# A change to a kernel

A Trainium2 kernel in raw Bass. Each change is traced through the code before it is run; then its result is given, and at the end why.

## The inputs

From the reference program:

~~~python
kernel_name = 'mk_adj_resnorm_d1_adj_512_d124f0'
_drawn_inputs = setup_inputs
def setup_inputs(seed: int = 0):
    np.random.seed(seed)
    _w = jnp.asarray
    def _rec_inputs():
        import jax
        import jax.numpy as jnp
        _gk = jax.random.key(seed)
        x = -0.0005963 + 1.001 * jax.random.normal(jax.random.fold_in(_gk, 1), (3327, 512), jnp.float32)
        _w = (1.0 + jnp.arange(3327, dtype=jnp.float32)) ** -0.5
        _w = _w / _w.mean()
        _pij = jnp.clip(0.00480914 * _w[:, None] * _w[None, :], 0.0, 1.0)
        _a = jax.random.uniform(jax.random.fold_in(_gk, 2), (3327, 3327)) < _pij
        _af = _a.astype(jnp.float32)
        adj = _af
        return x, adj
    x, adj = _rec_inputs()
    def _L0_gnn_setup():
        import jax, jax.numpy as jnp
        import numpy as np
        N = 6144
        D_IN = 512
        D_OUT = 512
        DENSITY = 0.005
        key = jax.random.key(seed)
        ks = jax.random.split(key, 12)
        x = jax.random.normal(ks[0], (N, D_IN), dtype=jnp.float32)
        adj_a = (jax.random.uniform(ks[1], (N, N)) < DENSITY).astype(jnp.float32)
        adj_b = (jax.random.uniform(ks[2], (N, N)) < DENSITY).astype(jnp.float32)
        W_sa = jax.random.normal(ks[3], (D_IN, D_OUT), dtype=jnp.float32) * (1.414 / np.sqrt(D_IN + D_OUT))
        a_sa = jax.random.normal(ks[4], (1, 2 * D_OUT), dtype=jnp.float32) * (1.414 / np.sqrt(1 + 2 * D_OUT))
        stdv = 1.0 / np.sqrt(D_OUT)
        W_gcnb = jax.random.uniform(ks[5], (D_IN, D_OUT), minval=-stdv, maxval=stdv, dtype=jnp.float32)
        b_gcnb = jax.random.uniform(ks[6], (D_OUT,), minval=-stdv, maxval=stdv, dtype=jnp.float32)
        s = 1.0 / np.sqrt(2 * D_IN)
        Wa = jax.random.uniform(ks[7], (1, 2 * D_IN), minval=-s, maxval=s, dtype=jnp.float32)
        ba = jax.random.uniform(ks[8], (1,), minval=-s, maxval=s, dtype=jnp.float32)
        Wb = jax.random.uniform(ks[9], (1, 2 * D_IN), minval=-s, maxval=s, dtype=jnp.float32)
        bb = jax.random.uniform(ks[10], (1,), minval=-s, maxval=s, dtype=jnp.float32)
        return {'x': x, 'adj_a': adj_a, 'adj_b': adj_b, 'W_sa': W_sa, 'a_sa': a_sa, 'W_gcnb': W_gcnb, 'b_gcnb': b_gcnb, 'Wa': Wa, 'ba': ba, 'Wb': Wb, 'bb': bb}
    _L0_gnn_all = _L0_gnn_setup()
    _L0_gnn_in = {k: v for k, v in _L0_gnn_all.items() if k in ('W_sa', 'a_sa', 'W_gcnb', 'b_gcnb', 'Wa', 'ba', 'Wb', 'bb', )}
    del _L0_gnn_all
    return {
        "x": x,
        "adj": adj,
        "L0_gnn_W_sa": _L0_gnn_in["W_sa"],
        "L0_gnn_a_sa": _L0_gnn_in["a_sa"],
        "L0_gnn_W_gcnb": _L0_gnn_in["W_gcnb"],
        "L0_gnn_b_gcnb": _L0_gnn_in["b_gcnb"],
        "L0_gnn_Wa": _L0_gnn_in["Wa"],
        "L0_gnn_ba": _L0_gnn_in["ba"],
        "L0_gnn_Wb": _L0_gnn_in["Wb"],
        "L0_gnn_bb": _L0_gnn_in["bb"],
    }
def setup_inputs(seed=0):
    import zlib
    import numpy as np
    out = dict(_drawn_inputs(seed))
    spreads = {}
    factors = {'L0_gnn_a_sa': 3.283, 'L0_gnn_b_gcnb': 21.63, 'L0_gnn_Wa': 3.196}
    for name, (base, spread) in spreads.items():
        noise = np.random.default_rng([zlib.crc32(name.encode()), seed]).standard_normal(out[name].shape)
        drawn = base * np.exp(spread * noise) if base else spread * noise
        out[name] = jnp.asarray(drawn.astype(out[name].dtype))
    for name, factor in factors.items():
        out[name] = (out[name] * factor).astype(out[name].dtype)
    return out
~~~

## The kernel

This version passes the check below. Parts that the changes do not touch are left out, as marked.

~~~python
from contextlib import ExitStack
import concourse.bass as bass
from concourse import mybir
ALU = mybir.AluOpType
ACT = mybir.ActivationFunctionType
AX_X = mybir.AxisListType.X
F32 = mybir.dt.float32
F32R = mybir.dt.float32r
BF16 = mybir.dt.bfloat16
P = 128
SLOPE = 0.01
EPS_ATTN = 1e-5
EPS_NORM = 1e-5
RING = 3
E_RING = 2
STAGES = 4
def chunks_of(tiles):
# ... lines 18 to 30 stand in the diff
            return ctx.enter_context(nc.sbuf_tensor(name, shape, dt))
        def psum(name, shape):
            return ctx.enter_context(nc.psum_tensor(name, shape, F32))
        def sem(name):
            return ctx.enter_context(nc.semaphore(name))
        x_hi = sb("x_hi", [P, TILES, D], F32R)
        x_lo = sb("x_lo", [P, TILES, D], F32R)
        w_hi = sb("w_hi", [P, 2, KT, D], F32R)
        w_lo = sb("w_lo", [P, 2, KT, D], F32R)
        width = [CHUNKS[s][1] for s in range(RING)]
        adj = [sb(f"adj{s}", [P, width[s], P]) for s in range(RING)]
        adj_r = [sb(f"adj_r{s}", [P, width[s], P], F32R) for s in range(RING)]
        e_hi = [sb(f"e_hi{s}", [P, width[s], P], F32R) for s in range(RING)]
        e_lo = [sb(f"e_lo{s}", [P, width[s], P], F32R) for s in range(RING)]
        e_raw = [sb(f"e_raw{s}", [P, max(width), P]) for s in range(E_RING)]
        esum = sb("esum", [P, 2, NC, P])
        zt_hi = sb("zt_hi", [P, 2, D], F32R)
        zt_lo = sb("zt_lo", [P, 2, D], F32R)
        work = sb("work", [P, STAGES, D])
        stage = [work[:, n, :] for n in range(STAGES)]
# ... lines 51 to 60 stand in the diff
        ones = sb("ones", [P, P])
        diag = sb("diag", [P, P])
# ... lines 63 to 75 stand in the diff
        factor = sb("factor", [P, 8])
        scratch = sb("scratch", [P, 16])
        norm = sb("norm", [P, 2, 2])
        z1 = [psum(f"z1_{n}", [P, D]) for n in range(2)]
        z2 = [psum(f"z2_{n}", [P, D]) for n in range(2)]
        zt = [psum(f"zt_{n}", [P, D]) for n in range(2)]
        proj = psum("proj", [P, D])
        misc = psum("misc", [P, D])
        l_psum = misc[:, 0:P]
        den_psum = misc[:, P:P + 1]
        staged = [sem(f"staged{n}") for n in range(STAGES)]
        vectors = sem("vectors")
        a_loaded = sem("a_loaded")
        bias_loaded = sem("bias_loaded")
        adj_loaded = [sem(f"adj_loaded{s}") for s in range(RING)]
# ... lines 91 to 97 stand in the diff
        cols_held = sem("cols_held")
        row_joined, row_dots, diag_ready = sem("row_joined"), sem("row_dots"), sem("diag_ready")
# ... lines 100 to 107 stand in the diff
        y_steps, stats_ready = sem("y_steps"), sem("stats_ready")
        factor_ready, moment_steps, norm_ready, y_ready = (sem(n) for n in ("factor_ready", "moment_steps",
                                                                            "norm_ready", "y_ready"))
        block = ctx.enter_context(nc.Block())
# ... lines 112 to 125 stand in the diff
            return isinstance(t, int) and t == LAST
        def has_older(t):
            return not isinstance(t, int) or t >= 2
        def x_rows(t):
            if isinstance(t, int):
                return x_hi[:, t, :].bitcast(F32), x_lo[:, t, :].bitcast(F32)
            return tuple(v[:, bass.ds(t, 1), :].rearrange("p o d -> p (o d)").bitcast(F32) for v in (x_hi, x_lo))
        @block.sync
# ... lines 134 to 182 stand in the diff
                sp.wait_ge(stored[n], 16 * TILES // 2)
        @block.gpsimd
        def _(pool):
            nc.gpsimd.memset(ident[:, :], 0.0).then_inc(ident_zero, 1)
            pool.wait_ge(ident_zero, 1)
            nc.gpsimd.affine_select(out=ident[:, :], in_=ident[:, :], compare_op=ALU.not_equal, fill=1.0, base=0,
                                    pattern=[[-1, P]], channel_multiplier=1).then_inc(ident_ready, 1)
            nc.gpsimd.memset(ones[:, :], 1.0).then_inc(ones_ready, 1)
            for n, value in enumerate((0.5, 1.0 / D, 0.25, EPS_NORM, -0.5, 1.5, 1.0)):
# ... lines 192 to 198 stand in the diff
                                        ALU.subtract).then_inc(w_lo_ready, 1)
            for m in range(2):
                for k in range(KT):
                    split_w(k, m)
            def moments(t, parity):
                s, m = stats[:, parity, :], scratch
                pool.wait_ge(stats_ready, t + 1)
                steps = [
                    (m[:, 0:2], s[:, 1:3], s[:, 4:6], ALU.add),
                    (m[:, 2:3], s[:, 1:2], s[:, 4:5], ALU.subtract),
                    (m[:, 3:4], m[:, 2:3], m[:, 2:3], ALU.mult),
                    (m[:, 4:6], m[:, 0:2], factor[:, 0:2], ALU.mult),
                    (m[:, 6:7], m[:, 3:4], factor[:, 2:3], ALU.mult),
                    (m[:, 7:8], m[:, 5:6], m[:, 6:7], ALU.add),
                    (m[:, 8:9], m[:, 7:8], factor[:, 3:4], ALU.add),
                    (m[:, 9:10], m[:, 8:9], factor[:, 4:5], ALU.pow),
                    (m[:, 10:11], m[:, 9:10], m[:, 9:10], ALU.mult),
                    (m[:, 11:12], m[:, 10:11], m[:, 8:9], ALU.mult),
                    (m[:, 12:13], m[:, 11:12], factor[:, 4:5], ALU.mult),
                    (m[:, 13:14], m[:, 12:13], factor[:, 5:6], ALU.add),
                    (norm[:, parity, 1:2], m[:, 13:14], m[:, 9:10], ALU.mult),
                    (norm[:, parity, 0:1], m[:, 4:5], factor[:, 6:7], ALU.mult),
                ]
                for n, (dst, a, b, op) in enumerate(steps):
                    if n:
                        pool.wait_ge(moment_steps, t * (len(steps) - 1) + n)
# ... lines 225 to 238 stand in the diff
                j, n = CHUNKS[c]
                e = e_raw[c % E_RING]
# ... lines 241 to 247 stand in the diff
                                                bias=r_col[:, j + k:j + k + 1])
                ins.then_inc(relu_done, 1)
                act.wait_ge(relu_done, t * NC + (c + 1))
                for k in range(n):
                    ins = nc.scalar.activation(e[:, k, :], e[:, k, :], ACT.Exp, scale=SLOPE - 1.0,
# ... lines 253 to 261 stand in the diff
                for g in range(2):
                    nc.scalar.activation(denom[:, parity, g:g + 1], gate_z[:, g:g + 1], ACT.Exp, scale=-1.0,
# ... lines 264 to 331 stand in the diff
                since(pe, denoms, t)
                for c in range(NC):
# ... lines 334 to 403 stand in the diff
                    nc.vector.tensor_tensor(x_lo[:, jt, :], stage[item % STAGES], x_hi[:, jt, :].bitcast(F32),
# ... lines 405 to 411 stand in the diff
                dve.wait_ge(row_joined, t + 1)
                dot(x_row[:, :], v_l[:, :], 1.0, 0.0, row_cols[:, parity, 2:3], row_dots, t * 3)
                for g in range(2):
                    dot(x_row[:, :], w_gate[:, g, 1, :], -1.0, gate_bias[:, g:g + 1], row_cols[:, parity, g:g + 1],
                        row_dots, t * 3 + (g + 1))
                since(dve, l_spread, t)
                dve.wait_ge(row_dots, t * 3 + 3)
                nc.vector.tensor_scalar(diag[:, :], ident[:, :], row_cols[:, parity, 2:3], None, ALU.mult) \
                    .then_inc(diag_ready, 1)
            def hold_cols(t, parity):
                nc.vector.tensor_copy(held_cols[:, :], row_cols[:, parity, :]).then_inc(cols_held, 1)
            def l_copy(t, parity):
                dve.wait_ge(l_spread, t + 1)
                nc.vector.tensor_copy(l_row[:, parity, :], l_psum).then_inc(l_ready, 1)
            def parts(t, parity, c):
                n = CHUNKS[c][1]
                s = c % RING
# ... lines 429 to 439 stand in the diff
                    .then_inc(e_lo_ready, 1)
                if c == 0:
                    since(dve, den_ready, t - 1)
# ... lines 443 to 483 stand in the diff
                dve.wait_ge(tanh_ready, t + 1)
                nc.vector.scalar_tensor_tensor(y[parity], y[parity], 0.5, lo, ALU.mult, ALU.add).then_inc(y_steps, 1)
                dve.wait_ge(y_steps, t * 2 + 1)
                nc.vector.scalar_tensor_tensor(y[parity], y[parity], 0.5, hi, ALU.add, ALU.add).then_inc(y_steps, 1)
                dve.wait_ge(y_steps, t * 2 + 2)
                nc.vector.bn_stats(stats[:, parity, :], y[parity]).then_inc(stats_ready, 1)
            def normalise(t, parity):
# ... lines 491 to 509 stand in the diff
                        if has_older(t):
                            add_bias(t - 2, parity)
# ... lines 512 to 536 stand in the diff
def kernel(x, adj, L0_gnn_W_sa, L0_gnn_a_sa, L0_gnn_W_gcnb, L0_gnn_b_gcnb, L0_gnn_Wa, L0_gnn_ba, L0_gnn_Wb,
           L0_gnn_bb):
    import numpy as np
    import concourse.bacc as bacc
    from concourse.bass_utils import run_bass_kernel_spmd
    x = np.asarray(x)
    adj = np.asarray(adj)
    nodes, d = x.shape
    tiles = -(-nodes // P)
    x_pad = np.zeros((tiles * P, d), x.dtype)
    x_pad[:nodes] = x
    adj_pad = np.zeros((tiles * P, tiles * P), adj.dtype)
    adj_pad[:nodes, :nodes] = adj
    adj_t = adj_pad.reshape(tiles, P, tiles, P).transpose(0, 3, 2, 1)
    arrays = {
# ... lines 552 to 558 stand in the diff
        "ba": np.asarray(L0_gnn_ba).reshape(1, 1),
        "wb": np.asarray(L0_gnn_Wb),
        "bb": np.asarray(L0_gnn_bb).reshape(1, 1),
    }
    arrays = {f"{name}_dram": np.ascontiguousarray(a) for name, a in arrays.items()}
# ... lines 564 to 566 left out
    out = nc.dram_tensor("out_dram", (tiles, P, d), F32, kind="ExternalOutput").ap()
    adj_resnorm_kernel(nc, *args, out)
    r = run_bass_kernel_spmd(nc, [arrays], core_ids=[0])
    return np.asarray(r.results[0]["out_dram"]).reshape(tiles * P, d)[:nodes]
~~~

## The check

Each version is built for the chip and then run in the instruction-level simulator with its race detector on. The run must end, and the outputs must be finite and agree with the reference within bounds. A version can fail by a data race, a semaphore race, a deadlock, NaN or inf, wrong values, a read of memory that it has not written, or a refusal by the build. The simulator fills memory that was never written with NaN and refuses most reads of bytes that still belong to an earlier tile. The race detector takes semaphore waits and drains, with what follows from them, as order. Queue order serves between TensorE's matmuls and transposes, except in the row-tile case below; on another engine it does not order a compute instruction's write after an earlier compute instruction's read, whatever the distance. It also counts as data races, when nothing orders them, two engines on one PSUM bank and 32-partition quadrant, reads included; two matmuls from different row tiles of one tiling mode into one bank and quadrant; and two Pool instructions in which different Q7 cores both read or both write the same 16 partitions, the cores being counted from each operand's start partition. A wait on an engine's compute instruction covers its earlier compute instructions. Most reads of SBUF or PSUM bytes last written under another tensor's name are refused, padding included.

## Change 1, to the kernel above

~~~diff
--- before.py
+++ after.py
@@ -18,13 +18,19 @@
     sizes = [5, 4, 4, 5, 4, 4]
     assert sum(sizes) == tiles and len(sizes) % RING == 0 and len(sizes) % E_RING == 0
     return [(sum(sizes[:c]), n) for c, n in enumerate(sizes)]
-def adj_resnorm_kernel(nc, x, adj_t, w_sa, a_sa, w_gcnb, b_gcnb, wa, ba, wb, bb, out):
+def groups_of(tiles):
+    sizes = [3] * 8 + [2]
+    assert sum(sizes) == tiles and 2 * len(sizes) % RING == 0
+    return [(sum(sizes[:g]), n) for g, n in enumerate(sizes)]
+def adj_resnorm_kernel(nc, x, adj_t, w_sa, w_sa_t, a_sa, w_gcnb, b_gcnb, wa, ba, wb, bb, out):
     TILES, _, D = x.shape
     KT = D // P
     CHUNKS = chunks_of(TILES)
     NC = len(CHUNKS)
+    GROUPS = groups_of(TILES)
+    EARLY = 2 * len(GROUPS)
     LAST = TILES - 1
-    NST = KT + TILES + KT
+    STAGED_X, STAGED_W = KT, KT + TILES
     assert TILES % 2 == 0
     with ExitStack() as ctx:
         def sb(name, shape, dt=F32):
@@ -51,10 +57,10 @@
         zs = work[:, 0:2, :]
         y = [work[:, 2, :], work[:, 3, :]]
         x_row = sb("x_row", [P, D])
+        work_a = x_row[:, :].rearrange("p (k m) -> p k m", k=KT)
         product = sb("product", [P, D], BF16)
-        a_row = [x_row[:, :], sb("a_right", [P, D])[:, :]]
         v_l = sb("v_l", [P, D])
-        v_r = a_row[1]
+        v_r = sb("v_r", [P, D])[:, :]
         w_gate = sb("w_gate", [P, 2, 2, D])
         bias_row = v_r
         ident = sb("ident", [P, P])
@@ -63,13 +69,14 @@
         l_row = sb("l_row", [P, 2, P])
         r_col = sb("r_col", [P, TILES])
         r_neg = sb("r_neg", [P, TILES])
-        v_col = sb("v_col", [P, 2, KT])
+        a_col = sb("a_col", [P, 2, KT])
         gate_bias = sb("gate_bias", [P, 2])
         row_cols = sb("row_cols", [P, 2, 3])
         held_cols = sb("held_cols", [P, 3])
         gate_z = sb("gate_z", [P, 2])
         denom = sb("denom", [P, 2, 4])
-        inverse = sb("inverse", [P, 2, 4])
+        gates = sb("gates", [P, 2, 2])
+        inverse = sb("inverse", [P, 2])
         row_w = sb("row_w", [P, 2])
         alpha = sb("alpha", [P, 2])
         stats = sb("stats", [P, 2, 6])
@@ -91,7 +98,7 @@
         stored = [sem(f"stored{n}") for n in range(2)]
         ident_zero, ident_ready = sem("ident_zero"), sem("ident_ready")
         ones_ready = sem("ones_ready")
-        v_dots, v_spread, v_ready = sem("v_dots"), sem("v_spread"), sem("v_ready")
+        a_spread, v_summed, v_ready = sem("a_spread"), sem("v_summed"), sem("v_ready")
         w_hi_ready, w_lo_ready = sem("w_hi_ready"), sem("w_lo_ready")
         x_hi_ready, r_dot, r_ready, x_lo_ready = sem("x_hi_ready"), sem("r_dot"), sem("r_ready"), sem("x_lo_ready")
         bias_neg = sem("bias_neg")
@@ -100,8 +107,9 @@
         l_spread, l_ready = sem("l_spread"), sem("l_ready")
         relu_done, exp_done, adj_r_ready = sem("relu_done"), sem("exp_done"), sem("adj_r_ready")
         masked, e_hi_ready, e_lo_ready, esum_ready = sem("masked"), sem("e_hi_ready"), sem("e_lo_ready"), sem("esum_ready")
-        chunk_used, den_ready = sem("chunk_used"), sem("den_ready")
+        adj_r_used, parts_used, den_ready = sem("adj_r_used"), sem("parts_used"), sem("den_ready")
         z_dots, gate_exp = sem("z_dots"), sem("gate_exp")
+        gate_denoms, gates_ready = sem("gate_denoms"), sem("gates_ready")
         denoms, inverses, alpha_ready, zs_ready = sem("denoms"), sem("inverses"), sem("alpha_ready"), sem("zs_ready")
         zt_ready, zt_hi_ready, zt_lo_ready = sem("zt_ready"), sem("zt_hi_ready"), sem("zt_lo_ready")
         proj_ready, u_ready, tanh_ready = sem("proj_ready"), sem("u_ready"), sem("tanh_ready")
@@ -112,14 +120,21 @@
         def since(eng, s, value):
             if not isinstance(value, int) or value > 0:
                 eng.wait_ge(s, value)
-        def for_tiles(eng, tile):
-            tile(0, 0)
-            tile(1, 1)
+        def for_tiles(eng, tile, start=0):
+            for t in range(start, 2):
+                tile(t, t)
             with eng.Fori(1, TILES // 2 - 1) as pair:
                 tile(pair * 2, 0)
                 tile(pair * 2 + 1, 1)
             tile(LAST - 1, 0)
-            tile(LAST, 1)
+        def piece(t, c):
+            return t * NC + (EARLY + c + (NC if last(t) else 0))
+        def copied(t, c):
+            return t * NC + (EARLY - 2 * NC + c)
+        def adj_landed(eng, base, c):
+            eng.wait_ge(adj_loaded[c % RING], base + (c // RING + 1) * 16)
+        def loads_before(t, again=True):
+            return t * (NC // RING * 16) + (EARLY // RING + (NC // RING if last(t) and again else 0)) * 16
         def first(t):
             return isinstance(t, int) and t == 0
         def last(t):
@@ -134,49 +149,69 @@
         def _(sp):
             def load_stage(n):
                 before = n - STAGES
-                if 0 <= before < KT:
-                    sp.wait_ge(v_dots, 2 * (before + 1))
-                    sp.wait_ge(w_lo_ready, before + 1)
-                elif before >= KT:
-                    sp.wait_ge(x_lo_ready, before - KT + 1)
-                if n < KT:
-                    rows = w_sa[n]
-                elif n < KT + TILES:
-                    rows = x[n - KT]
+                if 0 <= before < STAGED_X:
+                    sp.wait_ge(v_summed, KT + before + 1)
+                elif STAGED_X <= before < STAGED_W:
+                    sp.wait_ge(x_lo_ready, before - STAGED_X + 1)
+                elif before >= STAGED_W:
+                    sp.wait_ge(w_lo_ready, before - STAGED_W + 1)
+                if n < STAGED_X:
+                    rows = w_sa_t[n]
+                elif n < STAGED_W:
+                    rows = x[n - STAGED_X]
                 else:
-                    rows = w_gcnb[n - KT - TILES]
+                    rows = (w_sa, w_gcnb)[(n - STAGED_W) // KT][(n - STAGED_W) % KT]
                 sp.dma_start(stage[n % STAGES], rows).then_inc(staged[n % STAGES], 16)
-            def load_adj(t, c):
+            def load_early(g, t):
+                j, n = GROUPS[g]
+                number = 2 * g + t
+                since(sp, adj_r_ready, number - RING + 1)
+                sp.dma_start(adj[number % RING][:, 0:n, :], adj_t[t, :, j:j + n, :]) \
+                    .then_inc(adj_loaded[number % RING], 16)
+            def load_adj(t, c, copies, masks):
                 j, n = CHUNKS[c]
-                since(sp, masked, t * NC + (c - RING + 1))
-                since(sp, adj_r_ready, t * NC + (c - RING + 1))
+                since(sp, adj_r_ready, copies)
+                since(sp, masked, masks)
                 sp.dma_start(adj[c % RING][:, :, :], adj_t[t, :, j:j + n, :]).then_inc(adj_loaded[c % RING], 16)
             def store(t, parity):
                 sp.wait_ge(y_ready, t + 1)
                 sp.dma_start(out[t], y[parity]).then_inc(stored[parity], 16)
+            sp.dma_start(a_col[:, :, :], a_sa).then_inc(a_loaded, 16)
             for n in range(KT):
                 load_stage(n)
-            for n in range(2):
-                sp.dma_start(a_row[n], a_sa[:, n * D:(n + 1) * D].to_broadcast([P, D])).then_inc(a_loaded, 16)
+            load_early(0, 0)
+            load_early(0, 1)
             for n, w in enumerate((wa, wb)):
                 sp.dma_start(w_gate[:, n, :, :].rearrange("p h d -> p (h d)"),
                              w.to_broadcast([P, 2 * D])).then_inc(vectors, 16)
             for n, b in enumerate((ba, bb)):
                 sp.dma_start(gate_bias[:, n:n + 1], b.to_broadcast([P, 1])).then_inc(vectors, 16)
+            for g, (j, n) in enumerate(GROUPS):
+                for jt in range(j, j + n):
+                    load_stage(STAGED_X + jt)
+                if g + 1 < len(GROUPS):
+                    for t in range(2):
+                        load_early(g + 1, t)
             def tile(t, parity):
-                for c, (j, n) in enumerate(CHUNKS):
+                for c in range(NC):
+                    if isinstance(t, int) and t < 2:
+                        load_adj(t, c, EARLY, t * NC + (c - RING + 1))
+                    else:
+                        load_adj(t, c, 0, t * NC + (c - RING + 1))
                     if first(t):
-                        for jt in range(j, j + n):
-                            load_stage(KT + jt)
-                    load_adj(t, c)
+                        for w in range(2 * KT * c // NC, 2 * KT * (c + 1) // NC):
+                            load_stage(STAGED_W + w)
                 if first(t):
-                    for k in range(KT):
-                        load_stage(KT + TILES + k)
                     sp.wait_ge(x_lo_ready, TILES)
                     sp.dma_start(bias_row, b_gcnb.to_broadcast([P, D])).then_inc(bias_loaded, 16)
                 if has_older(t):
                     store(t - 2, parity)
             for_tiles(sp, tile)
+            for c in range(NC):
+                load_adj(LAST, c, copied(LAST, c) - (RING - 1), LAST * NC + min(c - RING + 1, 0))
+            for c in range(NC):
+                load_adj(LAST, c, copied(LAST, NC), LAST * NC + (c - RING + 1))
+            store(LAST - 2, 1)
             store(LAST - 1, 0)
             store(LAST, 1)
             for n in range(2):
@@ -192,7 +227,7 @@
                 nc.gpsimd.memset(factor[:, n:n + 1], value).then_inc(factor_ready, 1)
             pool.wait_ge(factor_ready, 7)
             def split_w(k, m):
-                n = k if m == 0 else KT + TILES + k
+                n = STAGED_W + m * KT + k
                 pool.wait_ge(staged[n % STAGES], 16 * (n // STAGES + 1))
                 pool.wait_ge(w_hi_ready, m * KT + k + 1)
                 nc.gpsimd.tensor_tensor(w_lo[:, m, k, :], stage[n % STAGES], w_hi[:, m, k, :].bitcast(F32),
@@ -225,14 +260,15 @@
                     ins = nc.gpsimd.tensor_tensor(dst, a, b, op)
                     ins.then_inc(moment_steps if n < len(steps) - 1 else norm_ready, 1)
             for_tiles(pool, moments)
+            moments(LAST, 1)
         @block.scalar
         def _(act):
             def w_part(k, m):
-                n = k if m == 0 else KT + TILES + k
+                n = STAGED_W + m * KT + k
                 act.wait_ge(staged[n % STAGES], 16 * (n // STAGES + 1))
                 nc.scalar.copy(w_hi[:, m, k, :], stage[n % STAGES]).then_inc(w_hi_ready, 1)
             def x_part(jt):
-                n = KT + jt
+                n = STAGED_X + jt
                 act.wait_ge(staged[n % STAGES], 16 * (n // STAGES + 1))
                 nc.scalar.copy(x_hi[:, jt, :], stage[n % STAGES]).then_inc(x_hi_ready, 1)
             def weights(t, parity, c):
@@ -241,7 +277,7 @@
                 if c == 0:
                     act.wait_ge(l_ready, t + 1)
                 if first(t):
-                    act.wait_ge(r_ready, 2 * (c + 1))
+                    act.wait_ge(r_ready, j + n)
                 since(act, esum_ready, t * NC + (c - E_RING + 1))
                 for k in range(n):
                     ins = nc.scalar.activation(e[:, k, :], l_row[:, parity, :], ACT.Relu,
@@ -253,9 +289,15 @@
                                                 bias=r_neg[:, j + k:j + k + 1])
                 ins.then_inc(exp_done, 1)
             def adjacency(t, c):
-                act.wait_ge(adj_loaded[c % RING], (t * (NC // RING) + (c // RING + 1)) * 16)
-                since(act, chunk_used, t * NC + (c - RING + 1))
+                adj_landed(act, loads_before(t, again=False), c)
+                act.wait_ge(adj_r_used, copied(t, c) - (RING - 1))
                 nc.scalar.copy(adj_r[c % RING][:, :, :], adj[c % RING][:, :, :]).then_inc(adj_r_ready, 1)
+            def adjacency_early(g, t):
+                n, number = GROUPS[g][1], 2 * g + t
+                act.wait_ge(adj_loaded[number % RING], (number // RING + 1) * 16)
+                since(act, adj_r_used, number - RING + 1)
+                nc.scalar.copy(adj_r[number % RING][:, 0:n, :], adj[number % RING][:, 0:n, :]) \
+                    .then_inc(adj_r_ready, 1)
             def gate_exps(t, parity):
                 act.wait_ge(z_dots, t * 2 + 2)
                 act.wait_ge(cols_held, t + 1)
@@ -264,68 +306,100 @@
                                          bias=held_cols[:, g:g + 1])
                 nc.scalar.activation(row_w[:, parity:parity + 1], held_cols[:, 2:3], ACT.Exp,
                                      scale=-SLOPE).then_inc(gate_exp, 1)
-            def zt_part(t):
-                act.wait_ge(zt_ready, t + 1)
-                since(act, proj_ready, t)
-                for h in range(2):
-                    ins = nc.scalar.copy(zt_hi[:, h, :], zt[h][:, :])
-                ins.then_inc(zt_hi_ready, 1)
+            def zt_part(t, h):
+                act.wait_ge(zt_ready, t * 2 + (2 - h))
+                since(act, proj_ready, t * 2 - h)
+                nc.scalar.copy(zt_hi[:, h, :], zt[h][:, :]).then_inc(zt_hi_ready, 1)
             def tanh_half(t, parity):
                 act.wait_ge(u_ready, t + 1)
                 nc.scalar.activation(y[parity], y[parity], ACT.Tanh, scale=0.5).then_inc(tanh_ready, 1)
-            for k in range(KT):
-                w_part(k, 0)
+            act.wait_ge(v_summed, KT)
+            nc.scalar.copy(v_r, zt[1][:, :]).then_inc(v_ready, 1)
+            for g, (j, n) in enumerate(GROUPS):
+                for jt in range(j, j + n):
+                    x_part(jt)
+                for t in range(2):
+                    adjacency_early(g, t)
+                if g == 1:
+                    act.wait_ge(v_summed, 2 * KT)
+                    nc.scalar.copy(v_l[:, :], zt[0][:, :]).then_inc(v_ready, 1)
+                if g == 7:
+                    weights(0, 0, 0)
+                    weights(0, 0, 1)
             def tile(t, parity):
-                for c, (j, n) in enumerate(CHUNKS):
+                for c in range(NC):
+                    if not (first(t) and c < 2):
+                        weights(t, parity, c)
+                    if has_older(t):
+                        adjacency(t, c)
                     if first(t):
-                        for jt in range(j, j + n):
-                            x_part(jt)
-                    weights(t, parity, c)
-                    adjacency(t, c)
+                        for w in range(2 * KT * c // NC, 2 * KT * (c + 1) // NC):
+                            w_part(w % KT, w // KT)
                     if c == 3 and not first(t):
                         gate_exps(t - 1, 1 - parity)
                         if has_older(t):
                             tanh_half(t - 2, parity)
                     if c == 5 and not first(t):
-                        zt_part(t - 1)
-                if first(t):
-                    for k in range(KT):
-                        w_part(k, 1)
+                        zt_part(t - 1, 1)
+                        zt_part(t - 1, 0)
             for_tiles(act, tile)
+            for c in range(NC):
+                adjacency(LAST, c)
+                if c < 3:
+                    weights(LAST, 1, c)
+                if c == 3:
+                    gate_exps(LAST - 1, 0)
+                    tanh_half(LAST - 2, 1)
+            zt_part(LAST - 1, 1)
+            zt_part(LAST - 1, 0)
+            weights(LAST, 1, 3)
             gate_exps(LAST, 1)
+            weights(LAST, 1, 4)
             tanh_half(LAST - 1, 0)
-            zt_part(LAST)
+            weights(LAST, 1, 5)
+            zt_part(LAST, 1)
+            zt_part(LAST, 0)
             tanh_half(LAST, 1)
         @block.tensor
         def _(pe):
-            def spread_v():
-                pe.wait_ge(ones_ready, 1)
-                for h in range(2):
-                    for k in range(KT):
-                        pe.wait_ge(diag_ready, h * KT + k + 1)
-                        nc.tensor.matmul(zt[h][:, k * P:(k + 1) * P], ones[:, :], diag[:, :], start=True,
-                                         stop=True).then_inc(v_spread, 1)
+            def sum_v(h):
+                for k in range(KT):
+                    pe.wait_ge(a_spread, (1 - h) * KT + k + 1)
+                    pe.wait_ge(staged[k], 16)
+                    nc.tensor.matmul(zt[h][:, :], work_a[:, k, :], stage[k], start=(k == 0),
+                                     stop=(k == KT - 1)).then_inc(v_summed, 1)
             def spread_l(t):
-                pe.wait_ge(diag_ready, t + (2 * KT + 1))
+                pe.wait_ge(diag_ready, t + 1)
                 nc.tensor.matmul(l_psum, ones[:, :], diag[:, :], start=True, stop=True).then_inc(l_spread, 1)
-            def chunk(t, parity, c):
+            def sum_z2(buffer, parity, j, n):
+                for k in range(n):
+                    jt = j + k
+                    nc.tensor.matmul(z2[parity][:, :], buffer[:, k, :], x_hi[:, jt, :], start=(jt == 0), stop=False)
+                    ins = nc.tensor.matmul(z2[parity][:, :], buffer[:, k, :], x_lo[:, jt, :], start=False,
+                                           stop=(jt == TILES - 1))
+                ins.then_inc(adj_r_used, 1)
+            def early(g, t):
+                j, n = GROUPS[g]
+                number = 2 * g + t
+                pe.wait_ge(adj_r_ready, number + 1)
+                pe.wait_ge(x_lo_ready, j + n)
+                sum_z2(adj_r[number % RING], t, j, n)
+            def chunk_z2(t, parity, c):
+                pe.wait_ge(adj_r_ready, copied(t, c) + 1)
+                if c == 0:
+                    pe.wait_ge(zs_ready, t * 2 - 2)
+                sum_z2(adj_r[c % RING], parity, *CHUNKS[c])
+            def chunk_z1(t, parity, c):
                 j, n = CHUNKS[c]
                 s = c % RING
-                pe.wait_ge(adj_r_ready, t * NC + (c + 1))
                 pe.wait_ge(e_lo_ready, t * NC + (c + 1))
-                if first(t):
-                    pe.wait_ge(x_lo_ready, j + n)
-                if c == 0:
-                    since(pe, zs_ready, t - 1)
                 for k in range(n):
                     jt = j + k
-                    begin, end = jt == 0, jt == TILES - 1
-                    nc.tensor.matmul(z2[parity][:, :], adj_r[s][:, k, :], x_hi[:, jt, :], start=begin, stop=False)
-                    nc.tensor.matmul(z2[parity][:, :], adj_r[s][:, k, :], x_lo[:, jt, :], start=False, stop=end)
-                    nc.tensor.matmul(z1[parity][:, :], e_hi[s][:, k, :], x_hi[:, jt, :], start=begin, stop=False)
+                    nc.tensor.matmul(z1[parity][:, :], e_hi[s][:, k, :], x_hi[:, jt, :], start=(jt == 0), stop=False)
                     nc.tensor.matmul(z1[parity][:, :], e_hi[s][:, k, :], x_lo[:, jt, :], start=False, stop=False)
-                    ins = nc.tensor.matmul(z1[parity][:, :], e_lo[s][:, k, :], x_hi[:, jt, :], start=False, stop=end)
-                ins.then_inc(chunk_used, 1)
+                    ins = nc.tensor.matmul(z1[parity][:, :], e_lo[s][:, k, :], x_hi[:, jt, :], start=False,
+                                           stop=(jt == TILES - 1))
+                ins.then_inc(parts_used, 1)
             def denominator(t, parity):
                 pe.wait_ge(esum_ready, t * NC + NC)
                 pe.wait_ge(l_ready, TILES if last(t) else t + 2)
@@ -334,70 +408,85 @@
                     ins = nc.tensor.matmul(den_psum, esum[:, parity, c, :], ones[:, 0:1], start=(c == 0),
                                             stop=(c == NC - 1))
                 ins.then_inc(den_ready, 1)
-            def turn(t):
-                pe.wait_ge(zs_ready, t + 1)
-                since(pe, zt_lo_ready, t)
-                for h in range(2):
-                    for k in range(KT):
-                        ins = nc.tensor.transpose(zt[h][:, k * P:(k + 1) * P], zs[:, h, k * P:(k + 1) * P],
-                                                   ident[:, :])
+            def turn(t, h):
+                pe.wait_ge(zs_ready, t * 2 + (2 - h))
+                since(pe, zt_lo_ready, t * 2 - h)
+                for k in range(KT):
+                    ins = nc.tensor.transpose(zt[h][:, k * P:(k + 1) * P], zs[:, h, k * P:(k + 1) * P], ident[:, :])
                 ins.then_inc(zt_ready, 1)
-            def project(t):
-                pe.wait_ge(zt_lo_ready, t + 1)
-                if first(t):
-                    pe.wait_ge(w_lo_ready, 2 * KT)
-                since(pe, u_ready, t)
-                steps = [(h, k, a, b) for h in range(2) for k in range(KT)
-                         for a, b in ((zt_hi, w_hi), (zt_hi, w_lo), (zt_lo, w_hi))]
-                for n, (h, k, a, b) in enumerate(steps):
-                    ins = nc.tensor.matmul(proj[:, :], a[:, h, k * P:(k + 1) * P], b[:, h, k, :], start=(n == 0),
-                                            stop=(n == len(steps) - 1))
+            def project(t, h):
+                pe.wait_ge(zt_lo_ready, t * 2 + (2 - h))
+                if h == 1:
+                    if first(t):
+                        pe.wait_ge(w_lo_ready, 2 * KT)
+                    since(pe, u_ready, t)
+                for k in range(KT):
+                    for a, b in ((zt_hi, w_hi), (zt_hi, w_lo), (zt_lo, w_hi)):
+                        ins = nc.tensor.matmul(proj[:, :], a[:, h, k * P:(k + 1) * P], b[:, h, k, :],
+                                               start=(h == 1 and k == 0 and a is zt_hi and b is w_hi),
+                                               stop=(h == 0 and k == KT - 1 and a is zt_lo))
                 ins.then_inc(proj_ready, 1)
-            spread_v()
-            spread_l(0)
+            sum_v(1)
+            sum_v(0)
+            for g in range(len(GROUPS)):
+                for t in range(2):
+                    early(g, t)
+                if g == 6:
+                    spread_l(0)
             def tile(t, parity):
                 for c in range(NC):
-                    chunk(t, parity, c)
-                    if c == 0 and not last(t):
+                    if has_older(t):
+                        chunk_z2(t, parity, c)
+                    chunk_z1(t, parity, c)
+                    if c == 0:
                         since(pe, denoms, t - 1)
                         spread_l(t + 1)
                     if c == 2 and not first(t):
-                        turn(t - 1)
+                        turn(t - 1, 1)
+                        turn(t - 1, 0)
                     if c == 4 and not first(t):
-                        project(t - 1)
+                        project(t - 1, 1)
+                        project(t - 1, 0)
                 denominator(t, parity)
             for_tiles(pe, tile)
-            turn(LAST)
-            project(LAST)
+            for c in range(NC):
+                chunk_z2(LAST, 1, c)
+                if c == 4:
+                    turn(LAST - 1, 1)
+                    turn(LAST - 1, 0)
+            chunk_z1(LAST, 1, 0)
+            project(LAST - 1, 1)
+            project(LAST - 1, 0)
+            for c in range(1, NC):
+                chunk_z1(LAST, 1, c)
+                if c == 4:
+                    turn(LAST, 1)
+            denominator(LAST, 1)
+            project(LAST, 1)
+            turn(LAST, 0)
+            project(LAST, 0)
         @block.vector
         def _(dve):
             def dot(in0, in1, scale, start, accum, done, count):
                 since(dve, done, count)
                 nc.vector.tensor_tensor_reduce(product[:, :], in0, in1, scale, start, ALU.mult, ALU.add,
                                                accum).then_inc(done, 1)
-            dve.wait_ge(a_loaded, 32)
-            for k in range(KT):
-                dve.wait_ge(staged[k], 16)
-                for h in range(2):
-                    dot(stage[k], a_row[h], 1.0, 0.0, v_col[:, h, k:k + 1], v_dots, 2 * k + h)
-            dve.wait_ge(ident_ready, 1)
-            dve.wait_ge(v_dots, 2 * KT)
-            for h in range(2):
+            dve.wait_ge(a_loaded, 16)
+            dve.wait_ge(ones_ready, 1)
+            for h in (1, 0):
+                if h == 0:
+                    dve.wait_ge(v_summed, KT)
                 for k in range(KT):
-                    since(dve, v_spread, h * KT + k)
-                    nc.vector.tensor_scalar(diag[:, :], ident[:, :], v_col[:, h, k:k + 1], None, ALU.mult) \
-                        .then_inc(diag_ready, 1)
-            dve.wait_ge(v_spread, 2 * KT)
-            nc.vector.tensor_copy(v_l[:, :], zt[0][:, :]).then_inc(v_ready, 1)
-            nc.vector.tensor_copy(v_r, zt[1][:, :]).then_inc(v_ready, 1)
+                    nc.vector.tensor_scalar(work_a[:, k, :], ones[:, :], a_col[:, h, k:k + 1], None, ALU.mult) \
+                        .then_inc(a_spread, 1)
             dve.wait_ge(vectors, 16 * 4)
             nc.vector.tensor_scalar(gate_bias[:, :], gate_bias[:, :], -1.0, None, ALU.mult).then_inc(bias_neg, 1)
-            dve.wait_ge(v_ready, 2)
             dve.wait_ge(bias_neg, 1)
-            def sources(c):
-                j, n = CHUNKS[c]
+            dve.wait_ge(v_ready, 1)
+            def sources(g):
+                j, n = GROUPS[g]
                 for jt in range(j, j + n):
-                    item = KT + jt
+                    item = STAGED_X + jt
                     dve.wait_ge(staged[item % STAGES], 16 * (item // STAGES + 1))
                     dot(stage[item % STAGES], v_r, 1.0, 0.0, r_col[:, jt:jt + 1], r_dot, jt)
                     dve.wait_ge(x_hi_ready, jt + 1)
@@ -405,7 +494,7 @@
                                             ALU.subtract).then_inc(x_lo_ready, 1)
                 dve.wait_ge(r_dot, j + n)
                 nc.vector.tensor_scalar(r_neg[:, j:j + n], r_col[:, j:j + n], -SLOPE, None, ALU.mult) \
-                    .then_inc(r_ready, 2)
+                    .then_inc(r_ready, n)
             def target(t, parity):
                 hi, lo = x_rows(t)
                 nc.vector.tensor_tensor(x_row[:, :], hi, lo, ALU.add).then_inc(row_joined, 1)
@@ -429,11 +518,13 @@
                 e = e_raw[c % E_RING][:, 0:n, :]
                 count = t * NC + (c + 1)
                 dve.wait_ge(exp_done, count)
-                dve.wait_ge(adj_loaded[s], (t * (NC // RING) + (c // RING + 1)) * 16)
+                adj_landed(dve, loads_before(t), c)
+                if has_older(t) and not last(t):
+                    dve.wait_ge(adj_r_ready, copied(t, c) + 1)
                 nc.vector.scalar_tensor_tensor(e, adj[s][:, :, :], 0.0, e, ALU.not_equal, ALU.mult) \
                     .then_inc(masked, 1)
                 dve.wait_ge(masked, count)
-                since(dve, chunk_used, t * NC + (c - RING + 1))
+                since(dve, parts_used, t * NC + (c - RING + 1))
                 nc.vector.tensor_copy(e_hi[s][:, :, :], e).then_inc(e_hi_ready, 1)
                 dve.wait_ge(e_hi_ready, count)
                 nc.vector.tensor_tensor(e_lo[s][:, :, :], e, e_hi[s][:, :, :].bitcast(F32), ALU.subtract) \
@@ -443,41 +534,48 @@
                 nc.vector.tensor_reduce(esum[:, parity, c, :], e.rearrange("p j i -> p i j"), AX_X, ALU.add) \
                     .then_inc(esum_ready, 1)
             def gate_dots(t, parity):
-                dve.wait_ge(chunk_used, t * NC + NC)
+                if last(t):
+                    dve.wait_ge(adj_r_used, copied(LAST, NC))
+                else:
+                    dve.wait_ge(parts_used, t * NC + NC)
                 for g in range(2):
                     dot(z2[parity][:, :], w_gate[:, g, 0, :], 1.0, 0.0, gate_z[:, g:g + 1], z_dots, t * 2 + g)
-            def scale_sums(t, parity):
+            def scale_z2(t, parity):
                 dve.wait_ge(gate_exp, t + 1)
-                nc.vector.tensor_scalar(denom[:, parity, 0:2], denom[:, parity, 0:2], 1.0, None, ALU.add)
+                nc.vector.tensor_scalar(denom[:, parity, 0:2], denom[:, parity, 0:2], 1.0, None, ALU.add) \
+                    .then_inc(gate_denoms, 1)
+                dve.wait_ge(gate_denoms, t + 1)
+                nc.vector.reciprocal(gates[:, parity, :], denom[:, parity, 0:2]).then_inc(gates_ready, 1)
+                dve.wait_ge(gates_ready, t + 1)
+                if first(t):
+                    dve.wait_ge(w_lo_ready, 2 * KT)
+                    dve.wait_ge(bias_loaded, 16)
+                since(dve, zt_ready, t * 2)
+                nc.vector.tensor_scalar(zs[:, 1, :], z2[parity][:, :], gates[:, parity, 1:2], None, ALU.mult) \
+                    .then_inc(zs_ready, 1)
+            def scale_z1(t, parity):
                 dve.wait_ge(den_ready, t + 1)
                 nc.vector.tensor_scalar(denom[:, parity, 2:3], den_psum, row_w[:, parity:parity + 1], EPS_ATTN,
                                         ALU.mult, ALU.add).then_inc(denoms, 1)
                 dve.wait_ge(denoms, t + 1)
-                nc.vector.reciprocal(inverse[:, parity, 0:3], denom[:, parity, 0:3]).then_inc(inverses, 1)
+                nc.vector.reciprocal(inverse[:, parity:parity + 1], denom[:, parity, 2:3]).then_inc(inverses, 1)
                 dve.wait_ge(inverses, t + 1)
-                nc.vector.scalar_tensor_tensor(alpha[:, parity:parity + 1], inverse[:, parity, 0:1],
-                                               row_w[:, parity:parity + 1], inverse[:, parity, 2:3], ALU.mult,
+                nc.vector.scalar_tensor_tensor(alpha[:, parity:parity + 1], gates[:, parity, 0:1],
+                                               row_w[:, parity:parity + 1], inverse[:, parity:parity + 1], ALU.mult,
                                                ALU.mult).then_inc(alpha_ready, 1)
-                if first(t):
-                    dve.wait_ge(w_lo_ready, 2 * KT)
-                    dve.wait_ge(bias_loaded, 16)
-                since(dve, zt_ready, t)
-                nc.vector.tensor_scalar(zs[:, 1, :], z2[parity][:, :], inverse[:, parity, 1:2], None, ALU.mult)
                 dve.wait_ge(alpha_ready, t + 1)
                 nc.vector.tensor_scalar(zs[:, 0, :], z1[parity][:, :], alpha[:, parity:parity + 1], None, ALU.mult) \
                     .then_inc(zs_ready, 1)
-            def zt_rest(t):
-                dve.wait_ge(zt_hi_ready, t + 1)
-                since(dve, proj_ready, t)
-                for h in range(2):
-                    ins = nc.vector.tensor_tensor(zt_lo[:, h, :], zt[h][:, :], zt_hi[:, h, :].bitcast(F32),
-                                                   ALU.subtract)
-                ins.then_inc(zt_lo_ready, 1)
+            def zt_rest(t, h):
+                dve.wait_ge(zt_hi_ready, t * 2 + (2 - h))
+                since(dve, proj_ready, t * 2 - h)
+                nc.vector.tensor_tensor(zt_lo[:, h, :], zt[h][:, :], zt_hi[:, h, :].bitcast(F32),
+                                        ALU.subtract).then_inc(zt_lo_ready, 1)
             def add_bias(t, parity):
-                dve.wait_ge(proj_ready, t + 1)
+                dve.wait_ge(proj_ready, t * 2 + 2)
                 if has_older(t):
                     dve.wait_ge(stored[parity], (t - parity) * 8)
-                nc.vector.scalar_tensor_tensor(y[parity], bias_row, inverse[:, parity, 1:2], proj[:, :],
+                nc.vector.scalar_tensor_tensor(y[parity], bias_row, gates[:, parity, 1:2], proj[:, :],
                                                ALU.mult, ALU.add).then_inc(u_ready, 1)
             def residual(t, parity):
                 hi, lo = x_rows(t)
@@ -491,19 +589,20 @@
                 dve.wait_ge(norm_ready, t + 1)
                 nc.vector.tensor_scalar(y[parity], y[parity], norm[:, parity, 0:1], norm[:, parity, 1:2],
                                         ALU.subtract, ALU.mult).then_inc(y_ready, 1)
+            for g in range(len(GROUPS)):
+                sources(g)
+                if g == 2:
+                    dve.wait_ge(v_ready, 2)
+                    dve.wait_ge(x_lo_ready, GROUPS[0][1])
+                    target(0, 0)
+                if g == 7:
+                    l_copy(0, 0)
             def tile(t, parity):
                 for c in range(NC):
-                    if first(t):
-                        sources(c)
-                        if c == 0:
-                            dve.wait_ge(x_lo_ready, CHUNKS[0][1])
-                            target(0, 0)
-                            l_copy(0, 0)
                     parts(t, parity, c)
-                    if c == 0 and not first(t):
-                        hold_cols(t - 1, 1 - parity)
-                    if c == 0 and not last(t):
+                    if c == 0:
                         if not first(t):
+                            hold_cols(t - 1, 1 - parity)
                             dve.wait_ge(cols_held, t)
                         target(t + 1, 1 - parity)
                     if c == 2:
@@ -512,25 +611,43 @@
                         if not first(t):
                             gate_dots(t - 1, 1 - parity)
                     if c == 3:
-                        if not last(t):
-                            l_copy(t + 1, 1 - parity)
+                        l_copy(t + 1, 1 - parity)
                         if not first(t):
-                            scale_sums(t - 1, 1 - parity)
+                            scale_z2(t - 1, 1 - parity)
+                            scale_z1(t - 1, 1 - parity)
                     if c == 4 and has_older(t):
                         residual(t - 2, parity)
                     if c == 5:
                         if not first(t):
-                            zt_rest(t - 1)
+                            zt_rest(t - 1, 1)
+                            zt_rest(t - 1, 0)
                         if has_older(t):
                             normalise(t - 2, parity)
             for_tiles(dve, tile)
+            for c in range(3):
+                parts(LAST, 1, c)
+            add_bias(LAST - 2, 1)
+            hold_cols(LAST - 1, 0)
+            gate_dots(LAST - 1, 0)
+            scale_z2(LAST - 1, 0)
+            scale_z1(LAST - 1, 0)
+            dve.wait_ge(gate_exp, LAST)
+            hold_cols(LAST, 1)
+            residual(LAST - 2, 1)
+            zt_rest(LAST - 1, 1)
+            zt_rest(LAST - 1, 0)
+            normalise(LAST - 2, 1)
+            parts(LAST, 1, 3)
+            gate_dots(LAST, 1)
+            parts(LAST, 1, 4)
+            scale_z2(LAST, 1)
             add_bias(LAST - 1, 0)
-            hold_cols(LAST, 1)
-            gate_dots(LAST, 1)
-            scale_sums(LAST, 1)
+            parts(LAST, 1, 5)
             residual(LAST - 1, 0)
-            zt_rest(LAST)
+            zt_rest(LAST, 1)
             normalise(LAST - 1, 0)
+            scale_z1(LAST, 1)
+            zt_rest(LAST, 0)
             add_bias(LAST, 1)
             residual(LAST, 1)
             normalise(LAST, 1)
@@ -552,7 +669,8 @@
         "x": x_pad.reshape(tiles, P, d),
         "adj_t": adj_t,
         "w_sa": np.asarray(L0_gnn_W_sa).reshape(d // P, P, d),
-        "a_sa": np.asarray(L0_gnn_a_sa),
+        "w_sa_t": np.asarray(L0_gnn_W_sa).T.reshape(d // P, P, d),
+        "a_sa": np.asarray(L0_gnn_a_sa).reshape(2, d // P, P).transpose(2, 0, 1),
         "w_gcnb": np.asarray(L0_gnn_W_gcnb).reshape(d // P, P, d),
         "b_gcnb": np.asarray(L0_gnn_b_gcnb).reshape(1, d),
         "wa": np.asarray(L0_gnn_Wa),
~~~

### Trace

1. Hunks in diff order.
- `groups_of` gives nine groups (eight of 3, one of 2), so `EARLY` = 18. The argument `w_sa_t` is new, and staging order becomes w_sa_t, x, then w_sa/w_gcnb.
- `work_a` becomes a view of `x_row`, `v_r` gets its own tensor, `a_col` replaces `v_col`, `gates` is split from `inverse`.
- Semaphores: `a_spread`, `v_summed`, `adj_r_used`, `parts_used`, `gate_denoms`, `gates_ready` come in; `v_dots`, `v_spread`, `chunk_used` go.
- `for_tiles` stops at LAST-1; `piece`, `copied`, `adj_landed`, `loads_before` are added.
- Sync: early adjacency loads; tile LAST loads its adjacency twice.
- Scalar, tensor, vector: z2 of tiles 0 and 1 is summed in the prologue; turn, project and zt work is split per h; LAST has a hand-written tail.
- Host: `w_sa_t`, and `a_sa` reshaped to [128, 2, 4].

2. Constants. Tiles = 26, NC = 6, RING = 3, LAST = 25. The loop covers t = 2..23, then t = 24 comes by hand. SBUF: `v_r` replaces `a_right` at the same size; `gates` adds 16 bytes and `inverse` drops 24.

3. Does the new v computation give the right values? `work_a[:, k, :]` is column a[h*512+k*128+m] spread over 128 columns, and `stage[k]` holds W.T rows, so the product is the sum over m of a[m]·W[d, m] in every partition. h = 1 goes to zt[1], then `v_r`; h = 0 goes to zt[0], then `v_l`. `v_summed` reaches 4 before `work_a` is rewritten. Scalar reads zt[1] while TensorE writes zt[0]: each is 2 KiB, one bank, so they do not collide. The values hold.

4. The preamble's `dve.wait_ge(ident_ready, 1)` is removed. Is `ident` ordered before `diag`? `dve.wait_ge(ones_ready, 1)` waits on a Pool memset issued after the affine_select, and a wait on an engine's compute instruction covers that engine's earlier compute instructions. The order remains.

5. Stage reuse. x item 4 overwrites slot 0 after `v_summed` ≥ 5, which is the h = 0, k = 0 matmul and so the last reader. Item 30 (first w_sa) overwrites item 26 after `x_lo_ready` ≥ 23, which is jt = 22. Items 34 and up wait for `w_lo_ready`. These are closed by the `before` branches.

6. Can the prologue block? At g = 7 scalar waits in `weights(0, 0, 0)` for `l_ready` ≥ 1. Vector's `l_copy` follows `sources(7)`, whose x_part copies scalar has issued. TensorE's `spread_l(0)` follows early(6, 1), needing 14 copies, also issued. `r_ready` has reached 9 after g = 2, enough for chunks 0 and 1. It proceeds.

7. Adjacency counts in the steady state. Slot 0 receives numbers 0, 3, .., 15 early, six loads, then two per tile. `loads_before(2)` = 64+96 = 160, and the first load of tile 2 brings 176, as awaited. A load at t ≥ 2 waits only on `masked`; vector's `masked` instruction was preceded by `adj_r_ready` ≥ copied+1, so the copy is also finished. No overwrite is exposed.

8. z banks. `chunk_z2(t)` waits `zs_ready` ≥ 2t-2, which means both halves of tile t-2 are scaled; z1 on the same parity follows in TensorE order. `turn(t, 1)` waits 2t+1 and `turn(t, 0)` 2t+2, matching zs[1] being written first. Consistent.

9. The tail, sync side. Before LAST, slot 0 has 6+50 = 56 loads, 896. The first pass `load_adj(LAST, c, copied(LAST, c) - (RING - 1), ..)` adds c = 0 (912) and c = 3 (928). The second pass is `load_adj(LAST, c, copied(LAST, NC), ..)`, and copied(25, 6) = 150+18-12+6 = 162. So its c = 0 waits for `adj_r_ready` ≥ 162. Copies up to tile 24 number 18+23·6 = 156; the tail's six bring exactly 162. The second pass therefore needs all six scalar copies of LAST, `adjacency(LAST, 5)` included.

10. The tail, vector side. The first work after `for_tiles` is `for c in range(3): parts(LAST, 1, c)`. In `parts`, `adj_landed(dve, loads_before(t), c)` has loads_before(25) = 25·32 + (6+2)·16 = 928, and for c = 0 the wait is 944. That value needs the second-pass load of chunk 0. Only after these three parts come `add_bias(LAST - 2, 1)`, `hold_cols(LAST - 1, 0)` and `gate_dots(LAST - 1, 0)`.

11. The tail, scalar side. The loop runs `adjacency(LAST, c)` first; at c = 0, 1, 2 also `weights`. At c = 3, after the copy (count 160), it calls `gate_exps(LAST - 1, 0)`, which begins `act.wait_ge(z_dots, t * 2 + 2)`: z_dots ≥ 50. Copies c = 4 and c = 5 come after that on the same queue.

12. Is z_dots 50 reached some other way? Each `gate_dots` adds 2. In the tile loop `gate_dots(t - 1, ..)` at t = 24 handles tile 23, giving 48. Tile 24's pair appears only in the tail, after parts(LAST, 1, 0..2). Hence: scalar at 160 copies waits for z_dots 50; vector waits for slot 0 at 944 before issuing those dots; sync waits for 162 copies before issuing that load; copies 161 and 162 stand behind scalar's wait. Could vector's wait be met by the first pass? That ends at 928. The Trainium skill's ScalarE/VectorE queue account is strict FIFO, so neither engine passes its wait. The cycle closes on every schedule.

13. Can TensorE free it? `chunk_z2(LAST, 1, 4)` needs copy 161, so TensorE also stops; nothing there increments `z_dots` or `adj_r_ready`.

14. Remaining places. The last tail lines, zt halves and stores, stand beyond the blocked point. The deadlock is certain, while no race, space or operand fault was found ahead of it. The forecast is that the run stops in the tail with scalar, vector and sync waiting on one another.

Verdict before the run: it deadlocks (chance of passing: 3 in 100).

### Result

The version deadlocked.

~~~text
DeadlockException: Deadlock detected!
simulate(): machine quiescent with 50 timeline(s) still parked — deadlock:
  core 0 I-1331: parked on SemWait { wait: SyncWait { sync_type: semaphore, id: 137, ant_name: Some("esum_ready"), wait_mode: sem_ge_imm, wait_value: Some(151), wait_reg: None }, receive_overhead_ns: 8 }
  core 0 I-2507: parked on SemWait { wait: SyncWait { sync_type: semaphore, id: 133, ant_name: Some("adj_r_ready"), wait_mode: sem_ge_imm, wait_value: Some(160), wait_reg: None }, receive_overhead_ns: 29 }
[cut]
~~~

## Trying a fix

The printed waits name two engines; the rest is cut. `esum_ready` 151 is scalar's wait in `weights(LAST, 1, 2)`: 25 * 6 + 2 - 2 + 1. Only `parts(LAST, 1, 0)` supplies it. That part waits for slot 0 at 944, the second-pass load, which sync holds until 162 copies. Scalar has issued 159, so TensorE's `chunk_z2(LAST, 1, 3)` waits for `adj_r_ready` 160. Steps 9, 10 and 13 hold; step 11 overlooks that scalar stops before `gate_exps`. The change's tail loop, `if c < 3` followed by `if c == 3`, sets this off. All six copies must precede any wait that depends on a second-pass part: both `weights(LAST, 1, 2)` and `gate_exps(LAST - 1, 0)`. Lowering sync's 162 would not help, because even chunk 3's copy stands behind the wait. Moving only one of the two calls leaves a cycle.

~~~diff
--- before.py
+++ after.py
@@ -346,9 +346,9 @@
             for c in range(NC):
                 adjacency(LAST, c)
-                if c < 3:
+                if c < 2:
                     weights(LAST, 1, c)
-                if c == 3:
-                    gate_exps(LAST - 1, 0)
-                    tanh_half(LAST - 2, 1)
+            weights(LAST, 1, 2)
+            gate_exps(LAST - 1, 0)
+            tanh_half(LAST - 2, 1)
             zt_part(LAST - 1, 1)
             zt_part(LAST - 1, 0)
~~~

Weights 0 and 1 need only `esum_ready` 149 and 150, from tile 24. Copy 5 needs `adj_r_used` 159, which TensorE gives before `turn(LAST - 1, 1)`. Thus 162 copies release the second pass, parts 0 to 2 release weights 2 and `z_dots` 50, and the later tail counts close through `zs_ready` 52 and `proj_ready` 52. No count or storage changes. The remaining risk is a race or wrong value in the tail that the deadlock hid, partly in left-out lines; a pass is likely. Chance of passing: 86 in 100.

The patched version passed the check.

The run confirms that all six copies now issue and the tail ends with right values; it was not run on a chip. The patch cures the cycle: `weights(LAST, 1, 2)`, `gate_exps` and `tanh_half` now stand behind the six copies. The try's "both" leaves out a third such wait: `tanh_half(LAST - 2, 1)` waits for `u_ready` 24, from `add_bias(LAST - 2, 1)`, which vector issues only after parts 0 to 2. The patch moves it as well. Vector's first three parts still hold back `gate_dots(LAST - 1, 0)`. "Steps 9, 10 and 13 hold": TensorE stops at c = 3, not 4. "need only": weights 0 also needs `l_ready` 26. "parts 0 to 2 release weights 2": part 0 does; part 2 needs it.

## Why change 1 failed

The rule follows from the code's waits and in-order queues: no copy that a load requires may stand behind a wait which that load must release. The Trainium skill's PSUM page calls ScalarE and VectorE strict FIFO. Before the change each chunk was loaded once, and its load waited only for the copy and mask three chunks back. The skill's hang page lists unsatisfiable waits as a cause, so a chip would hang too (not run).

The trace in hindsight. The circle vector, sync, scalar was right, but its scalar edge was the wrong wait. Steps 9 and 10 decided it. Step 11 passes over what "at c = 0, 1, 2 also `weights`" means at c = 2, so step 12's "scalar at 160 copies waits for z_dots 50" is false: scalar stands at 159. The `z_dots` wait at c = 3 would close a second circle, which is why the patched version moves that call too. Step 13's "`chunk_z2(LAST, 1, 4)` needs copy 161" is not where TensorE stops: it is c = 3, at 160. Step 7's "preceded by `adj_r_ready`" fails at t = 2, c = 0 to 2, where the masks are tile 1's, without that wait; scalar does not copy those loads, so its conclusion stands.

To carry over. When a load waits for copies made by another engine, check every wait that stands before the last of those copies on the copying engine, ring-reuse waits inside helper calls included, against what the consumer of that load issues only after its wait for the load.
